# A change to a kernel

A Trainium2 kernel in raw Bass. Each change is traced through the code before it is run; then its result is given, and at the end why.

## The inputs

From the reference program:

~~~python
kernel_name = 'mk_gps_d1_gnn_r32_3721e4'
~~~

The reference program's inputs, by name, type and shape:

~~~text
x: float32 [3125, 256]
src: int32 [53125]
dst: int32 [53125]
edge_weight: float32 [53125]
L0_gnn_eps: float32 [1]
L0_gnn_w1: float32 [256, 256]
L0_gnn_b1: float32 [256]
L0_gnn_w2: float32 [256, 256]
L0_gnn_b2: float32 [256]
L0_mix_Wq: float32 [256, 256]
L0_mix_bq: float32 [256]
L0_mix_Wk: float32 [256, 256]
L0_mix_bk: float32 [256]
L0_mix_Wv: float32 [256, 256]
L0_mix_bv: float32 [256]
L0_mix_Wfc: float32 [256, 256]
L0_mix_bfc: float32 [256]
L0_ffn_gamma: float32 [256]
L0_ffn_beta: float32 [256]
L0_ffn_Wr: float32 [256, 8]
L0_ffn_br: float32 [8]
L0_ffn_W1: float32 [8, 256, 512]
L0_ffn_b1: float32 [8, 512]
L0_ffn_W2: float32 [8, 512, 256]
L0_ffn_b2: float32 [8, 256]
~~~

## The kernel

This version passes the check below. Parts that the changes do not touch are left out, as marked.

~~~python
from contextlib import ExitStack
import numpy as np
import concourse.bass as bass
from concourse import mybir
F32 = mybir.dt.float32
BF16 = mybir.dt.bfloat16
I32 = mybir.dt.int32
U32 = mybir.dt.uint32
ALU = mybir.AluOpType
ACT = mybir.ActivationFunctionType
AX_X = mybir.AxisListType.X
P = 128
N, D = 3125, 256
KC = D // P
TP = 125
NT = N // TP
BT = 5
NB = NT // BT
EDGES = 53125
EP = 125
ET = EDGES // EP
G = 5
NG = ET // G
W = 64
RING = 4
NWIN = -(-N // W)
HEADS = 8
DK = D // HEADS
EX, HID = 8, 512
# ... lines 30 to 44 stand in the diff
        return
    eng.wait_ge(sem, value)
def build(nc, x, src, dst, edge_weight, gnn_eps, gnn_w1, gnn_b1, gnn_w2, gnn_b2,
          Wq, bq, Wk, bk, Wv, bv, Wfc, bfc, gamma, beta, Wr, br, W1, b1, W2, b2, out):
    ctx = ExitStack()
    with ctx:
        def sb(name, shape, dt=F32):
            return ctx.enter_context(nc.sbuf_tensor(name, shape, dt))
# ... lines 53 to 55 left out
        u_rows = [nc.dram_tensor(f"u_rows{c}", (nb * BT * TP, D), F32, kind="Internal").ap() for c, (_, nb) in enumerate(CHUNKS)]
        token_list = nc.dram_tensor("token_list", (SLOTS, 1), I32, kind="Internal").ap()
        y_rows = [nc.dram_tensor(f"y_rows{c}", (MT[c] * P, D), F32, kind="Internal").ap() for c in range(NCH)]
        bank = [ctx.enter_context(nc.psum_tensor(f"bank{i}", [P, 512], F32)) for i in range(8)]
# ... lines 60 to 69 left out
        w1s = piece(S4 * KC * HID).rearrange("p (s k h) -> p s k h", s=S4, k=KC)
        u = piece(2 * BT * D)[0:TP, :].rearrange("p (s t d) -> p s t d", s=2, t=BT)
        xnT = sb("xnT", [P, KC, N])
        aggT = sb("aggT", [P, KC, N + W])
        ring = sb("ring", [P, RING * G * D])
        msg = ring[0:EP, :].rearrange("p (s d) -> p s d", d=D)
        onehot = sb("onehot", [EP, 2 * G, W])
        w2e = sb("w2e", [P, EX, HC, D])
        b2e = sb("b2e", [P, EX, D])
# ... lines 79 to 81 left out
        wq, wk, wv, wf, wkT, wvT, wfT, t1, a2 = (square() for _ in range(9))
# ... lines 83 to 86 left out
        gmin = piece(NG)[0:EP, :]
        gminT = piece(1)[0:NG, :]
        gdiag = piece(NG)[0:NG, :]
        dstf = piece(ET)[0:EP, :].rearrange("p (g j) -> p g j", j=G)
        dstt = sb("dstt", [EP, ET], I32)
        srct = sb("srct", [EP, ET], I32)
        wt = sb("wt", [EP, ET])
        rel = sb("rel", [EP, NG, G])
# ... lines 95 to 101 stand in the diff
        curf = sb("curf", [1, 1])
        curi = sb("curi", [1, 1], I32)
        ident = sb("ident", [P, P])
        ones = sb("ones", [P, P])
        onesb = sb("onesb", [P, P], BF16)
        before = sb("before", [P, P], BF16)
# ... lines 108 to 110 left out
        eoff = sb("eoff", [P, NCH, EX])
# ... lines 112 to 118 left out
        gw1 = sb("gw1", [P, KC, D])
# ... lines 120 to 122 left out
        gammaT = sb("gammaT", [P, KC])
        betaT = sb("betaT", [P, KC])
        wr = sb("wr", [P, KC, EX])
        brb = sb("brb", [P, EX])
        b1T = sb("b1T", [P, EX * HC])
        st = sb("st", [TP, NT, 6])
# ... lines 129 to 138 left out
        macc = sb("macc", [TP, NT + NCH, EX], BF16)
        pp = sb("pp", [TP, BT, EX])
        ppm = sb("ppm", [TP, 2, BT, EX])
        posf = sb("posf", [TP, 2, NT])
        posi = sb("posi", [TP, 2, NT], I32)
        diff = sb("diff", [TP, NT])
        exd = sb("exd", [TP, NT])
        den = sb("den", [TP, NT])
        wtop = sb("wtop", [TP, 2, NT])
        cnti = sb("cnti", [TP, 2, EX], I32)
        cntf = sb("cntf", [TP, 5, EX])
        backf = sb("backf", [TP, 2, NT])
        backi = sb("backi", [TP, 2, NT], I32)
        trin = sb("trin", [TP, EX, EX])
        cond = sb("cond", [TP, max(MT), EX])
# ... lines 154 to 160 stand in the diff
        ue = sb("ue", [P, S4, D])
        tok = sb("tok", [P, S4], I32)
        x_in = [sem(f"x_in{c}") for c in range(NB)]
# ... lines 164 to 184 left out
        xbias_ready = sem("xbias_ready")
# ... lines 186 to 191 left out
        turn = sem("turn")
        act_turn = sem("act_turn")
        sp_turn = sem("sp_turn")
        msg_in = [sem(f"msg_in{r}") for r in range(RING)]
# ... lines 196 to 206 left out
        z_ready = sem("z_ready")
# ... lines 208 to 211 left out
        u_ready = sem("u_ready")
        pick_ready = sem("pick_ready")
        u_stored = sem("u_stored")
        uT_psum = sem("uT_psum")
        xfT_ready = sem("xfT_ready")
        logit_psum = sem("logit_psum")
        rank_psum = sem("rank_psum")
        pos_ready = sem("pos_ready")
        listed = sem("listed")
        count_psum = sem("count_psum")
        exd_ready = sem("exd_ready")
        table_ready = sem("table_ready")
        tok_in = [sem(f"tok_in{s}") for s in range(S4)]
        w1_in = [sem(f"w1_in{s}") for s in range(S4)]
        ue_in = [sem(f"ue_in{s}") for s in range(S4)]
        eturn = sem("eturn")
        ueT_psum = sem("ueT_psum")
        xfTe_ready = sem("xfTe_ready")
# ... lines 230 to 232 left out
        ye_ready = sem("ye_ready")
        y_stored = [sem(f"y_stored{s}") for s in range(2)]
        yback_in = [sem(f"yback_in{s}") for s in range(RING * G // 2)]
# ... lines 236 to 238 left out
        late_ready = sem("late_ready")
# ... lines 240 to 242 left out
        out_t = out.rearrange("(t p) d -> p t d", p=TP)
        picks = []
        PAIRS = [(t, min(2, NT - t)) for t in range(0, NT, 2)]
# ... lines 246 to 252 stand in the diff
        MIX_LOADS, GNN_LOADS, FFN_LOADS = 9, 3, 6
        FR = RING * G // 2
        PREFIX = []
# ... lines 256 to 307 stand in the diff
                    g0, i0, turns = a
                    with eng.Fori(0, turns) as q:
                        for k in range(S4):
                            if kind != "groups":
                                do["tile"](q, i0 + k)
                            if kind != "tiles":
                                do["group"](q, g0 + k)
                elif kind in ("group", "tile"):
                    do[kind](0, a[0])
                elif kind in do:
                    do[kind](*a)
        def run_all(eng, do, mark=None):
            run(eng, PREFIX, do)
            eng.wait_ge(late_ready, 1)
            late = eng.value_load(flagi[0:1, 1:2], min_val=0, max_val=1)
            at = list(mark) if mark else None
            with eng.If(late == 0):
                run(eng, EARLY, do)
            with eng.If(late == 1):
                if mark:
                    end, mark[:] = list(mark), at
                run(eng, LATE, do)
                assert not mark or mark == end
            run(eng, TAIL, do)
# ... lines 332 to 339 left out
        def _(sp):
            for c in range(NB):
                sp.dma_start(xres[:, c * BT:(c + 1) * BT, :], x_t[:, c * BT:(c + 1) * BT, :]).then_inc(x_in[c], 16)
                if c == 0:
                    sp.dma_start(srct[:], src).then_inc(edges_in, 16)
                    sp.dma_start(dstt[:], dst).then_inc(edges_in, 16)
                    sp.dma_start(wt[:], edge_weight).then_inc(edges_in, 16)
            for c in range(NB):
                sp.wait_ge(xn_ready, c + 1)
                sp.dma_start(xn_t[:, c * BT:(c + 1) * BT, :], xn[:, c * BT:(c + 1) * BT, 0:D]).then_inc(xn_stored, 16)
            sp.wait_ge(const_ready, CONSTS)
            sp.dma_start(token_list.rearrange("(p k) a -> p (k a)", p=P), zlist[:]).then_inc(list_zeroed, 16)
            sp.wait_ge(mix_psum, 10)
            sp.dma_start(w2e[:].rearrange("p e c d -> p (e c) d"), W2.rearrange("e (c p) d -> p (e c) d", p=P)).then_inc(w2_in, 16)
            def route(c, st):
                b = CHUNKS[c][0] + st
                if st < CHUNKS[c][1]:
                    sp.wait_ge(u_ready, b + 1)
                    sp.dma_start(u_t[c][:, st * BT:(st + 1) * BT, :], u[:, b % 2, :, :]).then_inc(u_stored, 16)
            def load_tokens(q, k):
                at = sp.value_load(tab_b[0:1, ds1(q, k)], min_val=0, max_val=SLOTS - P)
                if k >= S4:
                    sp.wait_ge(ue_in[k % S4], (q + k // S4) * 16)
                sp.sem_inc(sp_turn, 1)
                sp.dma_start(tok[:, k % S4:k % S4 + 1], token_list[bass.ds(at, P), :]).then_inc(tok_in[k % S4], 16)
            def load_w1(q, k):
                e = sp.value_load(tab_e[0:1, ds1(q, k)], min_val=0, max_val=EX - 1)
                wait_from(sp, h_psum, num(q, k) - S4 + 1)
# ... lines 368 to 380 stand in the diff
                if inner or k + TA <= last:
                    load_tokens(q, k + TA)
                if inner or k + WA <= last:
                    load_w1(q, k + WA)
# ... lines 385 to 391 stand in the diff
            def const(ins):
                ins.then_inc(const_ready, 1)
            const(pool.memset(ident[:], 0.0))
            const(pool.memset(ones[:], 1.0))
            const(pool.memset(xn[:, :, D:D + 1], 1.0))
            const(pool.memset(onesb[:], 1.0))
# ... lines 398 to 401 left out
            for c in range(NCH):
                pool.iota(eoff[:, c, :], [[STRIDE[c], EX]], base=LIST0[c], channel_multiplier=0, allow_small_or_imprecise_dtypes=True)
                pool.iota(iotaM[:, T0[c]:T0[c + 1]], [[1, MT[c]]], base=0, channel_multiplier=0, allow_small_or_imprecise_dtypes=True)
# ... lines 405 to 421 left out
            pool.memset(macc[:], 0.0).then_inc(const_ready, 1)
            pool.wait_ge(xn_stored, NB * 16)
            def gather(q, k):
                r = k % RING
                pool.wait_ge(idx_ready, num(q, k) + 1)
                pool.sem_inc(turn, 1)
                for j in range(G):
                    pool.indirect_dma_start(out=msg[:, r * G + j, :], out_offset=None, in_=xn_rows,
                                            in_offset=bass.IndirectOffsetOnAxis(ap=idxr[:, r * G + j:r * G + j + 1], axis=0)
                                            ).then_inc(msg_in[r], 16)
            def group(q, k):
                if not isinstance(q, int) or k + RING < NG:
                    gather(q, k + RING)
            def residual():
                wide = pool.value_load(flagi[0:1, 0:1], min_val=0, max_val=1)
                with pool.If(wide == 1):
                    with pool.Fori(0, NG) as g:
                        pool.wait_ge(r_idx, g + 1)
                        pool.sem_inc(turn, 1)
                        for j in range(G):
# ... lines 442 to 451 stand in the diff
                for t in range(b * BT, (b + 1) * BT):
                    for s in range(2):
                        pool.indirect_dma_start(out=token_list, out_offset=bass.IndirectOffsetOnAxis(ap=posi[:, s, t:t + 1], axis=0),
                                                in_=tokid[:, t:t + 1], in_offset=None).then_inc(listed, 16)
            def gather_tokens(q, k):
                wait_from(pool, ueT_psum, num(q, k) - S4 + 1)
                if not isinstance(q, int):
                    pool.sem_inc(eturn, 1)
                pool.wait_ge(tok_in[k % S4], (q + k // S4 + 1) * 16)
                if not isinstance(q, int):
# ... lines 462 to 471 stand in the diff
            def back(t):
                if t in (0, CHUNKS[-1][0] * BT):
                    n = T0[NCH - 1] if t == 0 else MTT
                    for s in range(2):
                        pool.wait_ge(y_stored[s], (n + 1 - s) // 2 * 16)
                    pool.wait_ge(table_ready, NCH)
                s = t % FR
                if t >= FR:
                    pool.wait_ge(res_ready, t - FR + 1)
                for a in range(2):
                    pool.indirect_dma_start(out=msg[:, 2 * s + a, :], out_offset=None, in_=y_rows[max(c for c in range(NCH) if CHUNKS[c][0] * BT <= t)],
# ... lines 483 to 489 stand in the diff
            for w, t in ((Wk, wk), (Wv, wv), (Wfc, wf), (Wq, wq)):
                act.dma_start(t[:, :, :], w.rearrange("(c p) i -> p c i", p=P)).then_inc(mixw_in, 16)
            for v, r in ((bk, bk_row), (bv, bv_row), (bfc, bfc_row), (gnn_b2, b2_row)):
                act.dma_start(r, v.rearrange("(a n) -> a n", a=1)).then_inc(mixw_in, 16)
            act.dma_start(bqc[:], bq).then_inc(mixw_in, 16)
            for c in range(NB):
                act.wait_ge(var_ready, c + 1)
                act.activation(sd[:, 0, c * BT:(c + 1) * BT], veps[:, 0, c * BT:(c + 1) * BT], ACT.Sqrt).then_inc(sd_ready, 1)
            for w, t in ((gnn_w1, gw1), (gnn_w2, gw2)):
                act.dma_start(t[:], w.rearrange("(c p) i -> p c i", p=P)).then_inc(gnnw_in, 16)
            act.dma_start(gb1[:], gnn_b1).then_inc(gnnw_in, 16)
            act.dma_start(gammaT[:], gamma).then_inc(ffnw_in, 16)
            act.dma_start(betaT[:], beta).then_inc(ffnw_in, 16)
            act.dma_start(wr[:], Wr.rearrange("(c p) e -> p c e", p=P)).then_inc(ffnw_in, 16)
# ... lines 504 to 507 left out
            def copy_idx(q, k):
                r = k % RING
                act.activation(idxr[:, r * G:(r + 1) * G], srct[:, bass.ds(num(q, k) * G, G)], ACT.Copy).then_inc(idx_ready, 1)
# ... lines 511 to 514 left out
            for n, (t0, nt) in enumerate(PAIRS):
                act.wait_ge(xnT_psum, n + 1)
                v = bank[n % 2][:, 0:KC * nt * TP].rearrange("p (c n) -> p c n", c=KC)
                cols = slice(t0 * TP, (t0 + nt) * TP)
                act.activation(xnT[:, :, cols], v, ACT.Copy)
                act.activation(aggT[:, :, cols], v, ACT.Identity, scale=eps1[:, 0:1]).then_inc(xnT_ready, 1)
# ... lines 521 to 532 left out
            def group(q, k):
                if not isinstance(q, int) or k + RING < NG:
                    act.wait_ge(group_psum, num(q, k) + 1)
                    copy_idx(q, k + RING)
            def residual():
                wide = act.value_load(flagi[0:1, 0:1], min_val=0, max_val=1)
                with act.If(wide == 1):
                    act.wait_ge(group_psum, NG)
                    act.activation(idxr[:, 0:G], srct[:, 0:G], ACT.Copy).then_inc(r_idx, 1)
                    with act.Fori(1, NG) as g:
                        act.wait_ge(r_psum, g * (NWIN - 1))
                        act.activation(idxr[:, 0:G], srct[:, bass.ds(g * G, G)], ACT.Copy).then_inc(r_idx, 1)
            def z(c):
                act.wait_ge(gnnw_in, GNN_LOADS * 16)
                act.wait_ge(ffnw_in, FFN_LOADS * 16)
# ... lines 548 to 554 stand in the diff
                b0, nb = CHUNKS[c]
                b = b0 + st
                if st < nb:
                    for s in range(2):
# ... lines 559 to 569 stand in the diff
                if c == NCH - 1:
                    act.wait_ge(diff_ready, 1)
                    act.activation(exd[:], diff[:], ACT.Exp).then_inc(exd_ready, 1)
                act.wait_ge(table_ready, c + 1)
            def store_y(q, k):
                act.wait_ge(ye_ready, num(q, k) + 1)
                act.sem_inc(act_turn, 1)
                c = chunk_of(k)
                at = num(q, k - T0[c]) * P
                act.dma_start(y_rows[c][slice(at, at + P) if isinstance(q, int) else bass.ds(at, P), :],
                              ye[:, k % 2, :]).then_inc(y_stored[k % 2], 16)
            def tile(q, k):
                i = num(q, k)
                e = act.value_load(tab_e[0:1, ds1(q, k)], min_val=0, max_val=EX - 1)
# ... lines 584 to 590 stand in the diff
                if inner or k - 2 >= T0[chunk_of(k)]:
                    store_y(q, k - 2)
                if not inner and k + 1 == T0[chunk_of(k) + 1]:
                    store_y(0, k - 1)
                    store_y(0, k)
            run_all(act, {"group": group, "mix": mix, "residual": residual, "z": z, "route": route, "table": table, "tile": tile})
        @block.vector
        def _(dve):
            steps = [0]
            def link(ins):
                steps[0] += 1
                ins.then_inc(dve_done, 1)
                dve.wait_ge(dve_done, steps[0])
            dve.wait_ge(eps_in, 16)
            link(dve.tensor_scalar(eps1[:], eps1[:], 1.0, None, ALU.add))
            for c in range(NB):
# ... lines 607 to 614 left out
                dve.tensor_scalar(veps[:, 0, ts], mv[:, ts, 1], LN_EPS, None, ALU.add).then_inc(var_ready, 1)
# ... lines 616 to 623 left out
            dve.tensor_reduce(gmin, dstf, AX_X, ALU.min).then_inc(gmin_ready, 1)
            dve.wait_ge(edge_psum, 1)
            link(dve.tensor_reduce(gminT, bank[5][0:NG, 0:EP], AX_X, ALU.min))
            dve.tensor_scalar(gdiag, ident[0:NG, 0:NG], gminT, None, ALU.mult).then_inc(gdiag_ready, 1)
            dve.wait_ge(edge_psum, 2)
            dve.tensor_copy(basei[:], bank[5][0:1, P:P + NG])
            link(dve.tensor_copy(basef[:], bank[5][0:EP, P:P + NG]))
            link(dve.tensor_tensor(rel[:], dstf, basef[:].unsqueeze(2).broadcast_to([EP, NG, G]), ALU.subtract))
            dve.tensor_reduce(relmax[:], rel[:].rearrange("p g j -> p (g j)"), AX_X, ALU.max).then_inc(relmax_ready, 1)
# ... lines 633 to 649 stand in the diff
                for j in range(G):
                    ins = dve.tensor_scalar(onehot[:, k % 2 * G + j, :], iotaW[0:EP, :], rel_flat[:, bass.ds(g * G + j, 1)],
                                            wt[:, bass.ds(g * G + j, 1)], ALU.is_equal, ALU.mult)
                ins.then_inc(onehot_ready, 1)
            def group(q, k):
# ... lines 655 to 658 left out
                if not isinstance(q, int) or k + 2 < NG:
                    onehots(q, k + 2)
                base = dve.value_load(basei[0:1, bass.ds(g, 1)], min_val=0, max_val=N - 1)
                wait_from(dve, group_added, g)
                window = aggT[:, :, bass.ds(base, W)]
                dve.tensor_tensor(window, window, bank[6 + k % 2][:, :].rearrange("p (c n) -> p c n", c=KC)[:, :, 0:W],
                                  ALU.add).then_inc(group_added, 1)
            def mix(n):
                if n == 5:
                    dve.wait_ge(mix_psum, 5)
                    dve.scalar_tensor_tensor(out=tl_row, in0=bk_row, scalar=float(N), in1=bank[1][0:1, 0:D], op0=ALU.mult,
                                             op1=ALU.add).then_inc(tl_ready, 1)
# ... lines 671 to 674 left out
                                                hmask[:].rearrange("p b d -> p (b d)"), ALU.mult)
                    ins.then_inc(ptm_ready, 1)
# ... lines 677 to 682 stand in the diff
                    dve.wait_ge(group_added, NG)
                    with dve.Fori(0, NG) as g:
                        dve.tensor_copy(relq[:], rel_flat[:, bass.ds(g * G, G)]).then_inc(r_rel, 1)
                        dve.tensor_copy(curf[:], basef[0:1, bass.ds(g, 1)]).then_inc(r_rel, 1)
                        with dve.Fori(0, NWIN - 1) as w:
# ... lines 688 to 690 left out
                            dve.tensor_scalar(relq[:], relq[:], float(W), None, ALU.subtract).then_inc(r_rel, 1)
                            dve.tensor_scalar(curf[:], curf[:], float(W), float(N), ALU.add, ALU.min).then_inc(r_rel, 1)
# ... lines 693 to 699 left out
                            dve.sem_inc(turn, 1)
# ... lines 701 to 703 left out
                            dve.tensor_tensor(window, window, bank[6][:, :].rearrange("p (c n) -> p c n", c=KC)[:, :, 0:W],
                                              ALU.add).then_inc(r_added, 1)
                            dve.wait_ge(r_added, n + 1)
            def x1_and_u(b):
# ... lines 708 to 713 left out
                for t in range(b * BT, (b + 1) * BT):
                    ins = dve.bn_stats(st[:, t, :], xres[:, t, :])
                link(ins)
                for t in range(b * BT, (b + 1) * BT):
                    ins = dve.bn_aggr(mv[:, t, :], st[:, t, :])
                link(ins)
                dve.tensor_scalar(veps[:, 0, ts], mv[:, ts, 1], LN_EPS, None, ALU.add).then_inc(var2_ready, 1)
# ... lines 721 to 724 left out
                dve.tensor_scalar(veps[:, 1, ts], rs[:, 2, ts], LN_EPS, None, ALU.add).then_inc(var2_ready, 1)
                dve.wait_ge(sd2_ready, 2 * b + 2)
                link(dve.reciprocal(rs[:, 1, ts], sd[:, 1, ts]))
# ... lines 728 to 740 stand in the diff
                    ins = dve.max(mx[:, b * BT + t, :], lg[:, t, :])
                link(ins)
# ... lines 743 to 750 left out
                link(dve.tensor_tensor(m12[:, ts, :], pick[:, 0, ts, :], pick[:, 1, ts, :], ALU.add))
                for t in range(b * BT, (b + 1) * BT):
                    dve.tensor_tensor(macc[:, t + c + 1, :], macc[:, t + c, :], m12[:, t, :], ALU.add).then_inc(pick_ready, 1)
                    dve.wait_ge(pick_ready, t + 1)
            def positions(c, b):
# ... lines 756 to 767 left out
                ins.then_inc(pos_ready, 1)
            def route(c, st):
                b0, nb = CHUNKS[c]
                if c == 0 and st == 0:
                    dve.wait_ge(ffnw_in, FFN_LOADS * 16)
                if st < nb:
                    x1_and_u(b0 + st)
                if 1 <= st <= nb:
                    top2(c, b0 + st - 1)
                if st >= 2:
                    positions(c, b0 + st - 2)
            def table(c):
                b0, nb = CHUNKS[c]
                if c == NCH - 1:
# ... lines 782 to 788 stand in the diff
                link(dve.tensor_tensor(trin[:], cntf[:, 0, :].unsqueeze(1).broadcast_to([TP, EX, EX]), tri[0:TP, :, :], ALU.mult))
                link(dve.tensor_reduce(cntf[:, 1, :], trin[:], AX_X, ALU.add))
                cd = cond[:, 0:M, :]
                link(dve.tensor_tensor(cd, cntf[:, 1, :].unsqueeze(1).broadcast_to([TP, M, EX]),
                                       iotaM[0:TP, tl].unsqueeze(2).broadcast_to([TP, M, EX]), ALU.is_le))
                link(dve.tensor_reduce(tabf[:, 0, 0:M], cd, AX_X, ALU.add))
                link(dve.tensor_tensor(cd, cd, cntf[:, 2, :].unsqueeze(1).broadcast_to([TP, M, EX]), ALU.mult))
                link(dve.tensor_reduce(tabf[:, 1, 0:M], cd, AX_X, ALU.add))
                dve.tensor_scalar(tab_e[:, tl], tabf[:, 0, 0:M], float(EX - 1), None, ALU.min)
                link(dve.tensor_tensor(tabf[:, 2, 0:M], tabf[:, 1, 0:M], baseM[0:TP, tl], ALU.add))
                link(dve.tensor_tensor(cntf[:, 3, :], cntf[:, 1, :], cntf[:, 0, :], ALU.subtract))
                link(dve.scalar_tensor_tensor(out=cntf[:, 4, :], in0=cntf[:, 3, :], scalar=-float(P), in1=eoff[0:TP, c, :],
                                              op0=ALU.mult, op1=ALU.add))
                for b in range(b0, b0 + nb):
# ... lines 803 to 806 left out
                    for s in range(2):
                        ins = dve.tensor_reduce(backf[:, s, ts], ppm[:, s, :, :], AX_X, ALU.add)
                    link(ins)
                ts = slice(b0 * BT, (b0 + nb) * BT)
                link(dve.tensor_tensor(backi[:, :, ts], posf[:, :, ts], backf[:, :, ts], ALU.subtract))
                dve.tensor_copy(tab_b[:, tl], tabf[:, 2, 0:M]).then_inc(table_ready, 1)
                dve.wait_ge(table_ready, c + 1)
                if c == NCH - 1:
                    dve.wait_ge(exd_ready, 1)
                    link(dve.tensor_scalar(den[:], exd[:], 1.0, None, ALU.add))
                    link(dve.reciprocal(wtop[:, 0, :], den[:]))
                    link(dve.tensor_tensor(wtop[:, 1, :], wtop[:, 0, :], exd[:], ALU.mult))
            def evac_xfT(q, k):
                i = num(q, k)
# ... lines 821 to 827 stand in the diff
                i = num(q, k)
                e = dve.value_load(tab_e[0:1, ds1(q, k)], min_val=0, max_val=EX - 1)
# ... lines 830 to 836 stand in the diff
            def tile(q, k):
                c = chunk_of(k)
                inner = not isinstance(q, int)
                if inner or k + 1 < T0[c + 1]:
                    evac_xfT(q, k + 1)
                if inner or k > T0[c]:
                    evac_y(q, k - 1)
                if not inner and k + 1 == T0[c + 1]:
                    evac_y(q, k)
            def back(t):
# ... lines 847 to 860 left out
        def _(pe):
# ... lines 862 to 878 left out
            pe.transpose(bank[5][0:NG, 0:EP], gmin, ident[0:EP, 0:EP]).then_inc(edge_psum, 1)
            pe.wait_ge(gdiag_ready, 1)
            pe.matmul(bank[5][0:EP, P:P + NG], ones[0:NG, 0:EP], gdiag, start=True, stop=True).then_inc(edge_psum, 1)
            pe.wait_ge(relmax_ready, 1)
            pe.transpose(bank[5][0:1, 256:256 + EP], relmax[:], ident[0:EP, 0:EP]).then_inc(edge_psum, 1)
# ... lines 884 to 935 left out
            def group(q, k):
                g, r, b = num(q, k), k % RING, k % 2
                pe.wait_ge(msg_in[r], (q + k // RING + 1) * (16 * G))
# ... lines 939 to 945 left out
            def residual():
                wide = pe.value_load(flagi[0:1, 0:1], min_val=0, max_val=1)
                with pe.If(wide == 1):
                    with pe.Fori(0, NG) as g:
                        pe.wait_ge(r_msg, (g + 1) * (16 * G))
                        pe.sem_inc(turn, 1)
# ... lines 952 to 958 left out
                            ins.then_inc(r_psum, 1)
                    pe.wait_ge(r_added, NG * (NWIN - 1))
# ... lines 961 to 974 stand in the diff
                wait_from(pe, x1_ready, t - 1)
                o = bank[4 + t % 2][0:TP, 0:D]
                cols = slice(t * TP, (t + 1) * TP)
                for k in range(KC):
                    pe.matmul(o, aggT[:, k, cols], gw2[:, k, :], start=(k == 0), stop=False)
# ... lines 980 to 996 stand in the diff
                rank = bank[RANK][0:TP, 0:BT * EX]
                pe.matmul(rank, before[0:TP, 0:TP], m12[:, ts, :].rearrange("p t e -> p (t e)"), start=True, stop=False)
                pe.matmul(rank, onesb[0:TP, 0:TP], macc[:, b * BT + c:(b + 1) * BT + c, :].rearrange("p t e -> p (t e)"),
                          start=False, stop=True).then_inc(rank_psum, 1)
            def route(c, st):
                b0, nb = CHUNKS[c]
                b = b0 + st
                if st == 0:
                    pe.wait_ge(z_ready, ZC[c + 1])
                if st < nb:
# ... lines 1007 to 1032 stand in the diff
                pe.wait_ge(xfTe_ready, i + 1)
                wait_from(pe, h_ready, i - 1)
# ... lines 1035 to 1050 stand in the diff
                pe.wait_ge(w2_in, 16)
                pe.wait_ge(table_ready, c + 1)
                u_transposes(0, T0[c])
            def tile(q, k):
# ... lines 1055 to 1057 left out
                if inner or k + 1 < T0[c + 1]:
                    u_transposes(q, k + 1)
                if inner or k > T0[c]:
                    second_layer(q, k - 1)
                if not inner and k + 1 == T0[c + 1]:
                    second_layer(q, k)
            run_all(pe, {"group": group, "mix": mix, "residual": residual, "z": z, "route": route, "table": table,
                         "head": head, "tile": tile})
def kernel(**inputs):
# ... lines 1067 to 1070 left out
    def cols(a, p):
# ... lines 1072 to 1093 left out
~~~

## The check

Each version is built for the chip and then run in the instruction-level simulator with its race detector on. The run must end, and the outputs must be finite and agree with the reference within bounds. A version can fail by a data race, a semaphore race, a deadlock, NaN or inf, wrong values, a read of memory that it has not written, or a refusal by the build. The simulator fills memory that was never written with NaN and refuses most reads of bytes that still belong to an earlier tile.

## Change 1, to the kernel above

~~~diff
--- before.py
+++ after.py
@@ -30,15 +30,15 @@
 HC = HID // P
 S4 = 4
 LN_EPS = 1e-5
-CHUNKS = ((0, 2), (2, 2), (4, 1))
-NCH = len(CHUNKS)
+NCH = NB
+CHUNKS = tuple((b, 1) for b in range(NCH))
 MT = [(2 * TP * BT * nb + EX * (P - 1)) // P for _, nb in CHUNKS]
 T0 = [sum(MT[:c]) for c in range(NCH + 1)]
 MTT = T0[NCH]
 STRIDE = [-(-TP * BT * nb // P) * P for _, nb in CHUNKS]
 LIST0 = [sum(EX * STRIDE[i] + MT[i] * P for i in range(c)) for c in range(NCH + 1)]
 SLOTS = LIST0[NCH]
-READY = (36, 70)
+READY = tuple(NG * (b0 + nb) // NB + 2 for b0, nb in CHUNKS[:-1])
 LN_EPS = 1e-5
 def wait_from(eng, sem, value):
     if isinstance(value, int) and value <= 0:
@@ -95,7 +95,7 @@
         basef = sb("basef", [EP, NG])
         basei = sb("basei", [1, NG], I32)
         relmax = sb("relmax", [EP, 1])
-        flagf = sb("flagf", [1, 8])
+        flagf = sb("flagf", [1, 16])
         flagi = sb("flagi", [1, 2], I32)
         idxr = sb("idxr", [EP, RING * G], I32)
         relq = sb("relq", [EP, G])
@@ -154,7 +154,7 @@
         tabf = sb("tabf", [TP, 3, max(MT)])
         tab_e = sb("tab_e", [TP, MTT], I32)
         tab_b = sb("tab_b", [TP, MTT], I32)
-        xfT = sb("xfT", [P, 2, KC, TP])
+        xfT = sb("xfT", [P, 2, KC, 2 * TP])
         hT = sb("hT", [P, 2, HC, P])
         xfTe = sb("xfTe", [P, 2, KC, P])
         ye = sb("ye", [P, 2, D])
@@ -246,7 +246,9 @@
         ZG = [[(t, min(4, (b0 + nb) * BT - t)) for t in range(b0 * BT, (b0 + nb) * BT, 4)] for b0, nb in CHUNKS]
         ZC = [sum(len(z) for z in ZG[:c]) for c in range(NCH + 1)]
         CONSTS = 13
-        UT, LOGIT, RANK = (0, 1), 2, 3
+        TPAIRS = [(t, min(2, (b + 1) * BT - t)) for b in range(NB) for t in range(b * BT, (b + 1) * BT, 2)]
+        BP = len(TPAIRS) // NB
+        UT, RANK, LOGIT, COUNT = 4, 4, 5, 5
         EPS_STEP = 1
         TA, GA, WA = 4, 3, 3
         MIX_STEPS = 10
@@ -256,52 +258,60 @@
         for n in range(1, MIX_STEPS + 1):
             PREFIX += [("group", n - 1), ("mix", n)]
         PREFIX += [("group", 10), ("group", 11)]
-        def routing(c, groups):
-            items = [("z", c)] + [("route", c, st) for st in range(CHUNKS[c][1] + 2)] + [("table", c), ("head", c)]
+        def routing(c):
+            return [(("z", c), 1), (("route", c, 0), 2), (("route", c, 1), 2), (("route", c, 2), 1), (("scatter", c), 1),
+                    (("table", c), 1)]
+        def ahead(c, groups, left):
             out = []
-            for it in items:
-                out.append(it)
-                if groups:
-                    out.append(("group", groups.pop(0)))
-            return out + [("group", g) for g in groups]
-        def tiles(c, g0, g1):
-            first, last = T0[c], T0[c + 1]
-            out, i, g = [("tile", first)], first + 1, g0
-            while i < first + 3:
-                if g < g1:
-                    out.append(("group", g))
-                    g += 1
-                out.append(("tile", i))
-                i += 1
-            if g1 - g0 >= S4:
-                turns = min((min(g1, NG - 4) - g) // S4, (last - S4 - i) // S4)
-                if turns > 0:
-                    out.append(("both", g, i, turns))
-                    i, g = i + S4 * turns, g + S4 * turns
-            while i < last:
-                if g < g1:
-                    out.append(("group", g))
-                    g += 1
-                elif last - S4 - i >= S4 and g == g1:
-                    turns = (last - S4 - i) // S4
-                    out.append(("tiles", 0, i, turns))
-                    i += S4 * turns
-                out.append(("tile", i))
-                i += 1
-            return out + [("group", x) for x in range(g, g1)]
-        RD = CHUNKS[0][1] + 5
-        EARLY = [("groups", 12, 0, (READY[0] - 12) // S4)]
-        EARLY += routing(0, list(range(READY[0], READY[0] + RD))) + tiles(0, READY[0] + RD, READY[1])
-        EARLY += routing(1, list(range(READY[1], READY[1] + RD))) + tiles(1, READY[1] + RD, NG)
-        LATE = [("groups", 12, 0, (NG - 4 - 12) // S4)] + [("group", g) for g in range(12 + (NG - 4 - 12) // S4 * S4, NG)] + [("residual",)]
-        LATE += routing(0, []) + tiles(0, NG, NG) + routing(1, []) + tiles(1, NG, NG)
-        TAIL = routing(2, [])
-        backs = list(range(CHUNKS[2][0] * BT))
-        for n, i in enumerate(range(T0[2], T0[3])):
-            TAIL.append(("tile", i))
-            while backs and backs[0] < (n + 1) * 20 // MT[2] + 1:
-                TAIL.append(("back", backs.pop(0)))
-        TAIL += [("back", t) for t in range(CHUNKS[2][0] * BT, NT)]
+            for j in range(TA):
+                turn = max(1, len(left) - (S4 - 1 - j)) if left else 1
+                for _ in range(turn):
+                    for other in (groups, left):
+                        if other:
+                            out.append(other.pop(0))
+                out.append(("tokens", c, j))
+                if j > 0:
+                    out.append(("row", c, j - 1))
+            return out + [("head", c)]
+        def between(steps, others):
+            out = []
+            for step, turns in steps:
+                out.append(step)
+                for _ in range(turns):
+                    for other in others:
+                        if other:
+                            out.append(other.pop(0))
+            return out
+        def tiles(c):
+            i = T0[c] + 3
+            turns = (T0[c + 1] - S4 - i) // S4
+            return ([("tile", n) for n in range(T0[c], i)] + [("tiles", 0, i, turns)]
+                    + [("tile", n) for n in range(i + S4 * turns, T0[c + 1])])
+        turns = (READY[0] - 12) // S4
+        EARLY = [("groups", 12, 0, turns)] + [("group", g) for g in range(12 + S4 * turns, READY[0])]
+        left = []
+        for c in range(NCH - 1):
+            g = [("group", n) for n in range(READY[c], READY[c + 1] if c + 2 < NCH else NG)]
+            EARLY += between(routing(c), [g, left])
+            EARLY += ahead(c, g, left)
+            left = [("tile", n) for n in range(T0[c], T0[c + 1])]
+            while g:
+                EARLY += [g.pop(0), left.pop(0)]
+        turns = (NG - RING - 12) // S4
+        LATE = [("groups", 12, 0, turns)] + [("group", g) for g in range(12 + S4 * turns, NG)] + [("residual",)]
+        for c in range(NCH - 1):
+            LATE += [step for step, _ in routing(c)] + ahead(c, [], [])
+            if c < NCH - 2:
+                LATE += tiles(c)
+        done = MT[NCH - 2] - len(left)
+        LATE += [("tile", n) for n in range(T0[NCH - 2], T0[NCH - 2] + done)]
+        TAIL = between(routing(NCH - 1), [left])
+        TAIL += ahead(NCH - 1, [], left)
+        backs = [("back", t) for t in range(CHUNKS[-1][0] * BT)]
+        for n in range(T0[NCH - 1], T0[NCH]):
+            TAIL.append(("tile", n))
+            TAIL += [backs.pop(0) for _ in range(min(2, len(backs)))]
+        TAIL += backs + [("back", t) for t in range(CHUNKS[-1][0] * BT, NT)]
         def run(eng, items, do, state=None):
             for kind, *a in items:
                 if kind in ("groups", "tiles", "both"):
@@ -368,13 +378,13 @@
                 sp.sem_inc(sp_turn, 1)
                 sp.dma_start(w1s[:, k % S4, :, :], W1.rearrange("e (k p) h -> e p k h", p=P)[bass.ds(e, 1), :, :, :]
                              .rearrange("e p k h -> p (e k) h")).then_inc(w1_in[k % S4], 16)
-            def head(c):
-                sp.wait_ge(table_ready, c + 1)
-                sp.wait_ge(listed, 2 * (CHUNKS[c][0] + CHUNKS[c][1]) * BT * 16)
-                for i in range(T0[c], T0[c] + TA):
-                    load_tokens(0, i)
-                for i in range(T0[c], T0[c] + WA):
-                    load_w1(0, i)
+            def tokens(c, j):
+                if j == 0:
+                    sp.wait_ge(table_ready, c + 1)
+                    sp.wait_ge(listed, 2 * (CHUNKS[c][0] + CHUNKS[c][1]) * BT * 16)
+                load_tokens(0, T0[c] + j)
+                if j < WA:
+                    load_w1(0, T0[c] + j)
             def tile(q, k):
                 inner = not isinstance(q, int)
                 last = T0[chunk_of(k) + 1] - 1
@@ -385,7 +395,7 @@
             def back(t):
                 sp.wait_ge(res_ready, t + 1)
                 sp.dma_start(out_t[:, t, :], xres[:, t, :]).then_inc(out_stored, 16)
-            run_all(sp, {"group": lambda q, k: None, "route": route, "head": head, "tile": tile, "back": back})
+            run_all(sp, {"group": lambda q, k: None, "route": route, "tokens": tokens, "tile": tile, "back": back})
             sp.wait_ge(out_stored, NT * 16)
         @block.gpsimd
         def _(pool):
@@ -442,10 +452,8 @@
                             pool.indirect_dma_start(out=msg[:, j, :], out_offset=None, in_=xn_rows,
                                                     in_offset=bass.IndirectOffsetOnAxis(ap=idxr[:, j:j + 1], axis=0)
                                                     ).then_inc(r_msg, 16)
-            def route(c, st):
-                b = CHUNKS[c][0] + st - 2
-                if st < 2:
-                    return
+            def scatter(c):
+                b = CHUNKS[c][0]
                 if b == 0:
                     pool.wait_ge(list_zeroed, 16)
                 pool.wait_ge(pos_ready, b + 1)
@@ -462,10 +470,10 @@
                     pool.sem_inc(eturn, 1)
                 pool.indirect_dma_start(out=ue[:, k % S4, :], out_offset=None, in_=u_rows[chunk_of(k)],
                                         in_offset=bass.IndirectOffsetOnAxis(ap=tok[:, k % S4:k % S4 + 1], axis=0)).then_inc(ue_in[k % S4], 16)
-            def head(c):
-                pool.wait_ge(u_stored, (CHUNKS[c][0] + CHUNKS[c][1]) * 16)
-                for i in range(T0[c], T0[c] + GA):
-                    gather_tokens(0, i)
+            def row(c, j):
+                if j == 0:
+                    pool.wait_ge(u_stored, (CHUNKS[c][0] + CHUNKS[c][1]) * 16)
+                gather_tokens(0, T0[c] + j)
             def tile(q, k):
                 if not isinstance(q, int) or k + GA < T0[chunk_of(k) + 1]:
                     gather_tokens(q, k + GA)
@@ -483,7 +491,7 @@
                                             in_offset=bass.IndirectOffsetOnAxis(ap=backi[:, a, t:t + 1], axis=0)).then_inc(yback_in[s], 16)
             for g in range(RING):
                 gather(0, g)
-            run_all(pool, {"group": group, "residual": residual, "route": route, "head": head, "tile": tile, "back": back})
+            run_all(pool, {"group": group, "residual": residual, "scatter": scatter, "row": row, "tile": tile, "back": back})
         @block.scalar
         def _(act):
             act.dma_start(eps1[:], gnn_eps.rearrange("(a n) -> a n", a=1).broadcast_to([P, 1])).then_inc(eps_in, 16)
@@ -548,7 +556,7 @@
                 for n, (t0, nt) in enumerate(ZG[c]):
                     act.wait_ge(z_psum, ZC[c] + n + 1)
                     for m in range(KC):
-                        ins = act.activation(aggT[:, m, t0 * TP:(t0 + nt) * TP], bank[2 * (n % 2) + m][:, 0:nt * TP], ACT.Relu,
+                        ins = act.activation(aggT[:, m, t0 * TP:(t0 + nt) * TP], bank[4 + m][:, 0:nt * TP], ACT.Relu,
                                              bias=gb1[:, m:m + 1])
                     ins.then_inc(z_ready, 1)
             def route(c, st):
@@ -559,11 +567,12 @@
                         act.wait_ge(var2_ready, 2 * b + s + 1)
                         act.activation(sd[:, s, b * BT:(b + 1) * BT], veps[:, s, b * BT:(b + 1) * BT], ACT.Sqrt).then_inc(sd2_ready, 1)
                 if 1 <= st <= nb:
-                    for t in range((b - 1) * BT, b * BT):
-                        act.wait_ge(uT_psum, t + 1)
-                        wait_from(act, logit_psum, t - 1)
+                    for n in range((b - 1) * BP, b * BP):
+                        act.wait_ge(uT_psum, n + 1)
+                        wait_from(act, logit_psum, n - 1)
+                        w = TPAIRS[n][1] * TP
                         for i in range(KC):
-                            ins = act.activation(xfT[:, t % 2, i, :], bank[UT[t % 2]][:, i * P:i * P + TP], ACT.Identity,
+                            ins = act.activation(xfT[:, n % 2, i, 0:w], bank[UT][:, i * w:(i + 1) * w], ACT.Identity,
                                                  scale=gammaT[:, i:i + 1], bias=betaT[:, i:i + 1])
                         ins.then_inc(xfT_ready, 1)
             def table(c):
@@ -584,7 +593,7 @@
                 wait_from(act, ye_psum, i - 1)
                 act.wait_ge(h_psum, i + 1)
                 for m in range(HC):
-                    ins = act.activation(hT[:, k % 2, m, :], bank[2 + k % 2][:, m * P:(m + 1) * P], ACT.Gelu,
+                    ins = act.activation(hT[:, k % 2, m, :], bank[1 + k % 2][:, m * P:(m + 1) * P], ACT.Gelu,
                                          bias=b1T[:, bass.ds(e * HC + m, 1)])
                 ins.then_inc(h_ready, 1)
                 inner = not isinstance(q, int)
@@ -633,17 +642,18 @@
             dve.wait_ge(edge_psum, 3)
             link(dve.tensor_reduce(flagf[:, 0:1], bank[5][0:1, 256:256 + EP], AX_X, ALU.max))
             dve.tensor_scalar(flagf[:, 1:2], flagf[:, 0:1], float(W), None, ALU.is_ge).then_inc(flag_ready, 1)
+            R = len(READY)
             for c, g in enumerate(READY):
                 ins = dve.tensor_reduce(flagf[:, 2 + c:3 + c], basef[0:1, g:NG], AX_X, ALU.min)
             link(ins)
-            for c in range(len(READY)):
+            for c in range(R):
                 last_node = (CHUNKS[c][0] + CHUNKS[c][1]) * BT * TP - 1
-                ins = dve.tensor_scalar(flagf[:, 4 + c:5 + c], flagf[:, 2 + c:3 + c], float(last_node), None, ALU.is_le)
+                ins = dve.tensor_scalar(flagf[:, 2 + R + c:3 + R + c], flagf[:, 2 + c:3 + c], float(last_node), None, ALU.is_le)
             link(ins)
-            link(dve.tensor_tensor(flagf[:, 6:7], flagf[:, 4:5], flagf[:, 5:6], ALU.max))
-            link(dve.tensor_tensor(flagf[:, 7:8], flagf[:, 6:7], flagf[:, 1:2], ALU.max))
+            link(dve.tensor_reduce(flagf[:, 2 + 2 * R:3 + 2 * R], flagf[:, 2 + R:2 + 2 * R], AX_X, ALU.max))
+            link(dve.tensor_tensor(flagf[:, 3 + 2 * R:4 + 2 * R], flagf[:, 2 + 2 * R:3 + 2 * R], flagf[:, 1:2], ALU.max))
             dve.tensor_copy(flagi[:, 0:1], flagf[:, 1:2])
-            dve.tensor_copy(flagi[:, 1:2], flagf[:, 7:8]).then_inc(late_ready, 1)
+            dve.tensor_copy(flagi[:, 1:2], flagf[:, 3 + 2 * R:4 + 2 * R]).then_inc(late_ready, 1)
             rel_flat = rel[:].rearrange("p g j -> p (g j)")
             def onehots(q, k):
                 g = num(q, k)
@@ -677,6 +687,7 @@
                 if n == MIX_STEPS:
                     dve.wait_ge(mix_psum, MIX_STEPS)
                     link(dve.tensor_tensor(xres[:], xres[:], bank[4][0:TP, 256:256 + D].unsqueeze(1).broadcast_to([TP, NT, D]), ALU.add))
+                    dve.sem_inc(xbias_ready, 1)
             def residual():
                 wide = dve.value_load(flagi[0:1, 0:1], min_val=0, max_val=1)
                 with dve.If(wide == 1):
@@ -728,13 +739,13 @@
                 link(dve.tensor_tensor(rs[:, 2, ts], rs[:, 0, ts], rs[:, 1, ts], ALU.mult))
                 if b >= 2:
                     dve.wait_ge(u_stored, (b - 1) * 16)
-                    dve.wait_ge(uT_psum, (b - 1) * BT)
+                    dve.wait_ge(uT_psum, (b - 1) * BP)
                 for t in range(b * BT, (b + 1) * BT):
                     ins = dve.tensor_scalar(u[:, b % 2, t % BT, :], xres[:, t, :], mv[:, t, 0:1], rs[:, 2, t:t + 1], ALU.subtract, ALU.mult)
                 ins.then_inc(u_ready, 1)
             def top2(c, b):
                 ts = slice(b * BT, (b + 1) * BT)
-                dve.wait_ge(logit_psum, (b + 1) * BT)
+                dve.wait_ge(logit_psum, (b + 1) * BP)
                 link(dve.tensor_tensor(lg[:], bank[LOGIT][0:TP, 0:BT * EX].rearrange("p (t e) -> p t e", e=EX),
                                        brb[0:TP, :].unsqueeze(1).broadcast_to([TP, BT, EX]), ALU.add))
                 for t in range(BT):
@@ -782,7 +793,7 @@
                     dve.tensor_tensor(diff[:], mx[:, :, 1], mx[:, :, 0], ALU.subtract).then_inc(diff_ready, 1)
                 M, tl = MT[c], slice(T0[c], T0[c + 1])
                 dve.wait_ge(count_psum, c + 1)
-                link(dve.tensor_scalar(cnti[:, 0, :], bank[RANK][0:TP, 448:448 + EX], float(P - 1), None, ALU.add))
+                link(dve.tensor_scalar(cnti[:, 0, :], bank[COUNT][0:TP, 448:448 + EX], float(P - 1), None, ALU.add))
                 link(dve.tensor_scalar(cnti[:, 1, :], cnti[:, 0, :], P.bit_length() - 1, None, ALU.logical_shift_right))
                 link(dve.tensor_copy(cntf[:, 0, :], cnti[:, 1, :]))
                 dve.tensor_scalar(cntf[:, 2, :], cntf[:, 0, :], -float(P), float(STRIDE[c]), ALU.mult, ALU.add)
@@ -821,7 +832,7 @@
                 wait_from(dve, h_psum, i - 1)
                 dve.wait_ge(ueT_psum, i + 1)
                 for c in range(KC):
-                    ins = dve.tensor_scalar(xfTe[:, k % 2, c, :], bank[k % 2][:, c * P:(c + 1) * P], gammaT[:, c:c + 1],
+                    ins = dve.tensor_scalar(xfTe[:, k % 2, c, :], bank[0][:, c * P:(c + 1) * P], gammaT[:, c:c + 1],
                                             betaT[:, c:c + 1], ALU.mult, ALU.add)
                 ins.then_inc(xfTe_ready, 1)
             def evac_y(q, k):
@@ -830,7 +841,7 @@
                 if k >= 2:
                     dve.wait_ge(y_stored[k % 2], (q * (S4 // 2) + k // 2) * 16)
                 dve.wait_ge(ye_psum, i + 1)
-                dve.tensor_tensor(ye[:, k % 2, :], bank[4 + k % 2][:, 0:D], b2e[:, bass.ds(e, 1), :].rearrange("p a d -> p (a d)"),
+                dve.tensor_tensor(ye[:, k % 2, :], bank[3][:, 0:D], b2e[:, bass.ds(e, 1), :].rearrange("p a d -> p (a d)"),
                                   ALU.add).then_inc(ye_ready, 1)
             def head(c):
                 evac_xfT(0, T0[c])
@@ -961,14 +972,17 @@
             def z(c):
                 pe.wait_ge(group_added, READY[c] if c < len(READY) else NG)
                 pe.wait_ge(gnnw_in, GNN_LOADS * 16)
-                wait_from(pe, ye_ready, T0[c])
+                if c:
+                    pe.wait_ge(table_ready, c)
+                else:
+                    pe.wait_ge(xbias_ready, 1)
                 for n, (t0, nt) in enumerate(ZG[c]):
-                    if n >= 2:
-                        pe.wait_ge(z_ready, ZC[c] + n - 1)
+                    if n >= 1:
+                        pe.wait_ge(z_ready, ZC[c] + n)
                     cols = slice(t0 * TP, (t0 + nt) * TP)
                     for m in range(KC):
                         for k in range(KC):
-                            ins = pe.matmul(bank[2 * (n % 2) + m][:, 0:nt * TP], gw1[:, k, m * P:(m + 1) * P], aggT[:, k, cols],
+                            ins = pe.matmul(bank[4 + m][:, 0:nt * TP], gw1[:, k, m * P:(m + 1) * P], aggT[:, k, cols],
                                             start=(k == 0), stop=(k == KC - 1))
                     ins.then_inc(z_psum, 1)
             def y_tile(t):
@@ -980,17 +994,22 @@
                 for k in range(KC):
                     ins = pe.matmul(o, xnT[:, k, cols], mixm[:, k, :], start=False, stop=(k == KC - 1))
                 ins.then_inc(y_psum, 1)
-            def transposes(t):
-                pe.wait_ge(u_ready, t // BT + 1)
-                wait_from(pe, xfT_ready, t - 1)
-                for c in range(KC):
-                    ins = pe.transpose(bank[UT[t % 2]][:, c * P:c * P + TP], u[:, t // BT % 2, t % BT, c * P:(c + 1) * P], ident[0:TP, 0:TP])
+            def transposes(n):
+                t0, nt = TPAIRS[n]
+                wait_from(pe, xfT_ready, n)
+                for t in range(t0, t0 + nt):
+                    for c in range(KC):
+                        o = (c * nt + t - t0) * TP
+                        ins = pe.transpose(bank[UT][:, o:o + TP], u[:, t // BT % 2, t % BT, c * P:(c + 1) * P], ident[0:TP, 0:TP])
                 ins.then_inc(uT_psum, 1)
-            def logits(t):
-                pe.wait_ge(xfT_ready, t + 1)
-                o = t % BT * EX
-                for c in range(KC):
-                    ins = pe.matmul(bank[LOGIT][0:TP, o:o + EX], xfT[:, t % 2, c, :], wr[:, c, :], start=(c == 0), stop=(c == KC - 1))
+            def logits(n):
+                t0, nt = TPAIRS[n]
+                pe.wait_ge(xfT_ready, n + 1)
+                for t in range(t0, t0 + nt):
+                    o = t % BT * EX
+                    for c in range(KC):
+                        ins = pe.matmul(bank[LOGIT][0:TP, o:o + EX], xfT[:, n % 2, c, (t - t0) * TP:(t - t0 + 1) * TP], wr[:, c, :],
+                                        start=(c == 0), stop=(c == KC - 1))
                 ins.then_inc(logit_psum, 1)
             def ranks(c, b):
                 ts = slice(b * BT, (b + 1) * BT)
@@ -1007,26 +1026,24 @@
                     for t in range(b * BT, (b + 1) * BT):
                         y_tile(t)
                 if 1 <= st <= nb:
-                    wait_from(pe, pick_ready, (b - 1) * BT)
-                    for t in range((b - 1) * BT, b * BT):
-                        transposes(t)
-                        if t > (b - 1) * BT:
-                            logits(t - 1)
-                    logits(b * BT - 1)
+                    pe.wait_ge(u_ready, b)
+                    for n in range((b - 1) * BP, b * BP):
+                        transposes(n)
+                        if n > (b - 1) * BP:
+                            logits(n - 1)
+                    logits(b * BP - 1)
                 if st >= 2:
-                    wait_from(pe, pos_ready, b - 2)
                     pe.wait_ge(pick_ready, (b - 1) * BT)
                     ranks(c, b - 2)
             def table(c):
                 last = CHUNKS[c][0] + CHUNKS[c][1]
-                pe.wait_ge(pos_ready, last)
-                pe.matmul(bank[RANK][0:TP, 448:448 + EX], onesb[0:TP, 0:TP], macc[:, last * BT + c, :], start=True, stop=True).then_inc(count_psum, 1)
+                pe.matmul(bank[COUNT][0:TP, 448:448 + EX], onesb[0:TP, 0:TP], macc[:, last * BT + c, :], start=True, stop=True).then_inc(count_psum, 1)
             def u_transposes(q, k):
                 i = num(q, k)
-                wait_from(pe, xfTe_ready, i - 1)
+                wait_from(pe, xfTe_ready, i)
                 pe.wait_ge(ue_in[k % S4], (q + k // S4 + 1) * 16)
                 for c in range(KC):
-                    ins = pe.transpose(bank[k % 2][:, c * P:(c + 1) * P], ue[:, k % S4, c * P:(c + 1) * P], ident[:])
+                    ins = pe.transpose(bank[0][:, c * P:(c + 1) * P], ue[:, k % S4, c * P:(c + 1) * P], ident[:])
                 ins.then_inc(ueT_psum, 1)
             def first_layer(q, k):
                 i = num(q, k)
@@ -1035,16 +1052,16 @@
                 pe.wait_ge(w1_in[k % S4], (q + k // S4 + 1) * 16)
                 for m in range(HC):
                     for c in range(KC):
-                        ins = pe.matmul(bank[2 + k % 2][:, m * P:(m + 1) * P], w1s[:, k % S4, c, m * P:(m + 1) * P], xfTe[:, k % 2, c, :],
+                        ins = pe.matmul(bank[1 + k % 2][:, m * P:(m + 1) * P], w1s[:, k % S4, c, m * P:(m + 1) * P], xfTe[:, k % 2, c, :],
                                         start=(c == 0), stop=(c == KC - 1))
                 ins.then_inc(h_psum, 1)
             def second_layer(q, k):
                 i = num(q, k)
                 e = pe.value_load(tab_e[0:1, ds1(q, k)], min_val=0, max_val=EX - 1)
                 pe.wait_ge(h_ready, i + 1)
-                wait_from(pe, ye_ready, i - 1)
+                wait_from(pe, ye_ready, i)
                 for m in range(HC):
-                    ins = pe.matmul(bank[4 + k % 2][:, 0:D], hT[:, k % 2, m, :], w2e[:, bass.ds(e, 1), m, :].rearrange("p a d -> p (a d)"),
+                    ins = pe.matmul(bank[3][:, 0:D], hT[:, k % 2, m, :], w2e[:, bass.ds(e, 1), m, :].rearrange("p a d -> p (a d)"),
                                     start=(m == 0), stop=(m == HC - 1))
                 ins.then_inc(ye_psum, 1)
             def head(c):
~~~

### Trace

1. Hunks in order.
 - `CHUNKS`: five chunks of one batch each; `MT`, `T0`, `LIST0`, `SLOTS` and `READY` follow.
 - `flagf`: 8 to 16 columns. `xfT`: slots of 2*TP columns.
 - Bank names: `UT, RANK, LOGIT, COUNT = 4, 4, 5, 5`, plus `TPAIRS` and `BP`.
 - Schedule lists rewritten, with `tokens`, `row` and `scatter` replacing parts of `head` and `route`.
 - SP and Pool handlers for those steps.
 - ACT: z from banks 4 and 5, paired xfT evacuation, hT from banks 1 and 2.
 - DVE: flags generalised, `xbias_ready` incremented, waits counted in `BP`, COUNT bank, ueT in bank 0, ye in bank 3.
 - PE: the matching writes, with several waits changed or dropped.

2. Sizes. MT = (1250+1016)//128 = 17 per chunk, so T0 = 0, 17, 34, 51, 68, 85. STRIDE = 640; each chunk takes 8*640+17*128 = 7296 slots, so SLOTS = 36480 = 285*128. `macc` has 25+5 = 30 columns, and the last count reads column 25+4 = 29. Legal.
 READY = 19, 36, 53, 70, R = 4. The minima sit in `flagf` columns 2..5, comparisons in 6..9, the maximum in 10 and the final flag in 11, below 16. Each stage ends in a `link`, so the reduce over 6:10 follows its writers.

3. Space. `xfT` grows from 2000 to 4000 bytes per partition; tables of MTT columns grow by 56 bytes each, and `cond` and `tabf` shrink by 440 together. Net growth is about 2 KiB. The arena behind `piece` is left out, so the total cannot be formed; a residual risk stays open.

4. EARLY by hand. `("groups",12,0,1)` does groups 12..15, then 16..18. For c=0, g has 17 groups; `routing` turns sum to 8, `ahead` with empty `left` takes 4, and 5 remain, each paired with a tile: left = 12.
 For c=1: routing pops 8 of each (g 9, left 4); in `ahead` j=0 takes max(1,4-3)=1, then one each, so left = 0 and g = 5. Again 12 remain. c=2 is identical.
 For c=3, g is 70..84, 15 groups: 8+4 gone, 3 paired, left = 14. `done` = 3, and LATE adds tiles 51..53, so both branches meet TAIL at the same tile. TAIL pops 8, then 3, 1, 1, 1 = 14. The counts close.

5. LATE loop: `tiles(c)` starts at T0+3 with turns = (17-4-3)//4 = 2, covering T0+3..T0+10, then T0+11..T0+16. The furthest inner prefetch is T0+10+4 = T0+14, inside the chunk. The group loop gives 17 turns, groups 12..79; the furthest gather is 83, below 85.

6. Does prefetch for chunk c wait on tiles that come after it? At j=0 three old tiles remain. `load_w1` for T0 waits `h_psum` ≥ T0-3, the first layer of tile T0-4, which is already issued. At j=2 the wait is T0-1, tile T0-2, just popped. `load_tokens(0,T0+j)` waits `ue_in` for tile T0+j-4; for T0+3 that is tile T0-1, gathered in pool tile T0-4. With k=17: slot 1 has been gathered for 1, 5, 9, 13 = 64, and 17//4*16 = 64. `row` 0 waits `ueT_psum` ≥ T0-3, also earlier. Rows run 0..2, equal to GA = 3, and tile T0 gathers T0+3. No cycle.

7. Single banks in the expert path. Bank 0: `u_transposes(k+1)` waits `xfTe_ready` ≥ k+1, the evacuation of tile k. That evacuation is in DVE tile k-1 or `head`, before anything it could depend on. Bank 3: `second_layer(k-1)` waits `ye_ready` ≥ k-1, given by `evac_y(k-2)` in DVE tile k-1. At a chunk end, `second_layer(k)` waits for `evac_y(k-1)`, which DVE issues before `evac_y(k)`. `evac_y(k)` needs the store of k-2, and ACT issues that in tile k before `store_y(k-1)`. Banks 1 and 2 alternate under `wait_from(pe, h_ready, i - 1)`. No collision or hang.

8. Bank 4 over one chunk: z, y, UT, RANK. z group n=1 waits `z_ready` ≥ ZC[c]+1, so both banks have been evacuated. `route` st 0 waits ZC[c+1] before `y_tile`; `y_tile` alternates under `x1_ready`. st 1 waits `u_ready` ≥ b0+1, later than every x1 read of the batch.
 `transposes(n)` waits `xfT_ready` ≥ n. A pair writes columns up to 2*2*125 = 500, within one 512-column bank, at o = (c*nt+t-t0)*125; ACT reads `i*w:(i+1)*w` with the same layout. `logits(n)` waits `xfT_ready` n+1, so the last pair is out of bank 4 before `ranks`. The positions read precedes `table_ready`, which next z awaits.

9. Bank 5: the logits follow the y reads by `u_ready`. Was the dropped `wait_from(pe, pick_ready, (b-1)*BT)` needed? For the previous chunk, `pe.wait_ge(table_ready, c)` in z now implies its `top2` and count read finished. COUNT at 448 follows `ranks`, which waited `pick_ready` ≥ (b0+1)*BT; that increment comes after the linked `lg` read of bank 5. The removed `pos_ready` wait protected only RANK, now in bank 4, so it is not needed. The Trainium skill's PSUM page makes two engines on one bank and quadrant an error even at different columns, so this ordering carries the case.

10. `xfT` and counts: slot n%2 is overwritten after `logit_psum` ≥ n-1, meaning pair n-2 was consumed. BP = 3; `top2` waits (b+1)*3, and `u` reuse waits `uT_psum` ≥ (b-1)*3, batch b-2 transposed. The short pair uses w = 125 on both sides.

11. First z: could it overwrite bank 4 under the bias read? `dve.sem_inc(xbias_ready,1)` follows `link`, whose wait completes that read, and PE waits it. A queue-only increment would not signal completion by itself, but the preceding `dve_done` wait does. The mix evacuations are left out. ACT issues groups 12..18 after its mix steps, and z also waits `group_added` 19, whose gathers depend on those index copies.

12. z and later groups: `READY[c]` groups are added; later ones touching the chunk raise the late flag through `basef[0:1, g:NG]` against `last_node`. aggT columns stay disjoint on the early path.

13. Backs: `back(0)` waits 34 stores in each parity for 68 tiles, all issued before TAIL tile 68. `back(20)` uses 43 and 42 for 85, after tile 84 is issued. TAIL places 20 backs at two per tile, and the five last ones follow.

14. No printed line yields a fault. The riskiest new access is z writing banks 4 and 5 while routing of the previous chunk may still be read; `pe.wait_ge(table_ready, c)` closes it, with `xbias_ready` for c=0. Remaining doubt is the 2 KiB growth against an unseen total, and hidden mix lines. Forecast: the version passes.

Verdict before the run: it passes the check (chance of passing: 79 in 100).

### Result

The version passed the check.

## Why change 1 passed

A near version failed with a data race:

~~~text
RaceCondition: Single-core race (core 0)
WRITE(ue) without proper synchronization with prior op WRITE(ue) that updates ue_in3 to 16, but this WRITE only waited on ue_in3 >= 0. Both are SDMA packets (numbered per (queue, engine) ring, over the whole run, in the order their producers registered them): prior is packets on SWDGE queue 0 (qPoolDynamic) engines 0,1,2,3,4,5,6,7,8,9,10,11,12,13,14,15 (#193 on engine 0); current is packets on SWDGE queue 0 (qPoolDynamic) engines 0,1,2,3,4,5,6,7,8,9,10,11,12,13,14,15 (#199 on engine 0): same ring (engine 0), but no packet from #193 up to (not including) #199 carries DMB or WB, and a bit on the [cut]
[cut]
~~~

From that version to this one:

~~~diff
--- before.py
+++ after.py
@@ -264,5 +264,5 @@
         def ahead(c, groups, left):
             out = []
-            for j in range(S4 + 1):
+            for j in range(TA):
                 turn = max(1, len(left) - (S4 - 1 - j)) if left else 1
                 for _ in range(turn):
@@ -270,6 +270,5 @@
                         if other:
                             out.append(other.pop(0))
-                if j < S4:
-                    out.append(("tokens", c, j))
+                out.append(("tokens", c, j))
                 if j > 0:
                     out.append(("row", c, j - 1))
~~~

The place that could most easily have broken is the row prefetch into `ue`. `for j in range(TA)` gives j = 0..3, so `row` runs for 0, 1, 2, which equals GA = 3. Pool `tile(T0)` then issues `gather_tokens(q, k + GA)` for T0+3, the first gather of that tile. Slot 3 is next written for tile 7; its `wait_from(pool, ueT_psum, ...)` asks for 4, and tile 3's transpose follows PE's wait on `ue_in[3]` ≥ 16.

With `range(S4 + 1)`, j reached 4 and `row(c, 3)` was issued as well, so tile T0+3 was gathered twice. In chunk 0 the `ueT_psum` wait for k = 3 is 0, and `tok_in[3]` ≥ 16 already held, so nothing ordered the second gather after the first. The message fits: both writes go to `ue`, the prior raises `ue_in3` to 16, the current waited only for 0. It names no tile, but only the first gather into slot 3 raises `ue_in3` to 16, and tile 7's gather is ordered behind it through `ueT_psum`, so the pair is tile 3's two gathers.

The deciding rule, from the message and the Trainium skill's DMA page, is that a shared ring does not order the two writes; a completion wait does. The second increment would also put `ue_in3` one gather ahead of its readers' counts (not run).

On a chip. No chip run of this version is shown, and a pass in the simulator leaves that open.

The trace in hindsight. The forecast was right. Step 6 decided the point the near version shows, with "Rows run 0..2, equal to GA = 3, and tile T0 gathers T0+3". It asked about a cycle, though, and never followed the second write of a `ue` slot; step 14 ranked z on banks 4 and 5 as riskiest. Recounted: MT, T0, READY, the EARLY and TAIL pops, the loop turns and the back waits all agree with the code. Steps 3 and 11 rested on left-out lines: the arena total and the mix evacuations. The pass settles for the simulator and build that the space fits and that the hidden mix lines leave no race with the first z.

To carry over. When a prologue that issues prefetches is split into schedule steps, count its issues against the distance the steady-state step uses: one issue too many gathers the same tile twice into one slot with no wait between.
